# A change to a kernel

A Trainium2 kernel in raw Bass. Each change is traced through the code before it is run; then its result is given, and at the end why.

## The kernel

This version passes the check below. Parts that the changes do not touch are left out, as marked.

~~~python
from contextlib import ExitStack
import numpy as np
import concourse.bass as bass
from concourse import mybir
F32, BF16, U8 = mybir.dt.float32, mybir.dt.bfloat16, mybir.dt.uint8
ALU, ACT, AX = mybir.AluOpType, mybir.ActivationFunctionType, mybir.AxisListType
B, S, D = 16, 56, 128
T = B * S
TT = T // 128
HALF = T // 2
BH = B // 2
L = 1500
KT, KN = 12, 125
H = 16
# ... lines 15 to 17 left out
BANK = 512
# ... lines 19 to 23 left out
QC = 2 * S
# ... lines 25 to 38 left out
    def __init__(self, sem, dims, step=1, base=0):
        self.sem, self.dims, self.step, self.base = sem, dims, step, base
# ... lines 41 to 47 left out
class Banks:
    def __init__(self, kern, name, banks, order):
        self.banks, n = banks, len(banks)
# ... lines 51 to 55 left out
        self.psum = kern.psum
# ... lines 57 to 60 left out
    def emptied(self, *key):
        return self.sems[self.index[key] % len(self.banks)]
# ... lines 63 to 67 left out
def half(a, c):
    return a[:, c * HALF:(c + 1) * HALF]
# ... lines 70 to 73 left out
def spread(cols, n):
    p, m = cols.shape
    return cols.unsqueeze(2).broadcast_to([p, m, n])
class Kernel:
    def __init__(self, nc, ctx, dr, out):
        self.nc, self.ctx, self.dr, self.out = nc, ctx, dr, out
        self.names, self.sems = {}, {}
        sb = lambda *a: self.sb(ctx, *a)
# ... lines 82 to 87 left out
        self.ident = sb("ident", [128, 128])
        self.ident_b = sb("ident_bf16", [128, 128], BF16)
# ... lines 90 to 95 left out
        self.psum = ctx.enter_context(nc.psum_tensor("psum", [128, 8, BANK], F32))
# ... lines 97 to 103 left out
        self.ln_rstd = self.events("ln_rstd", N_LN)
        self.ln_spread = self.events("ln_spread", N_LN, 2)
# ... lines 106 to 113 stand in the diff
            name = f"{name}_{self.names[name]}"
        return stack.enter_context(self.nc.sbuf_tensor(name, shape, dt))
# ... lines 116 to 118 left out
        sem, base = self.sems[name]
        self.sems[name] = (sem, base + count)
        return sem, base
    def events(self, name, *dims, step=1, base=0):
        sem, had = self.sem(name, base + step * int(np.prod(dims)))
        return Signal(sem, dims, step, had + base)
    def adaln(self, n, c):
        return [self.gb[:, n, k, c * BH:(c + 1) * BH] for k in range(2)]
class Setup:
# ... lines 128 to 134 left out
        self.done = k.events("adaln_done")
    def sync(self, e):
# ... lines 137 to 142 stand in the diff
        k = self.k
        e.memset(k.ident[:, :], 0.0)
# ... lines 145 to 147 left out
        e.affine_select(out=k.ident[:, :], in_=k.ident[:, :], compare_op=ALU.not_equal, fill=1.0,
                        base=0, pattern=[[-1, 128]], channel_multiplier=1)
# ... lines 150 to 155 stand in the diff
        e.wait_ge(self.arrived.sem, self.arrived())
        for g in range(2):
# ... lines 158 to 180 left out
def ln_tensor(e, k, n, src):
    for c in range(2):
        e.matmul(k.psum[:, c, 0:HALF], k.mean_w, half(src, c)).then_inc(k.ln_mean.sem, 1)
# ... lines 184 to 187 left out
        mm = e.matmul(k.psum[:, 4, i:i + 1], k.sq[:, i * 128:(i + 1) * 128], k.mean_w[:, 0:1])
# ... lines 189 to 191 left out
        mm = e.matmul(k.psum[:, 2 + i // 4, (i % 4) * 128:(i % 4 + 1) * 128],
                      k.stats[:, TT + i:TT + i + 1].broadcast_to([128, 128]), k.ident[:, :])
        if i in (3, TT - 1):
            mm.then_inc(k.ln_spread.sem, 1)
def ln_scalar(e, k, n):
# ... lines 197 to 200 left out
    e.activation(k.stats[:, 0:TT], k.psum[:, 4, 0:TT], ACT.Sqrt, bias=k.eps_col).then_inc(k.ln_std.sem, 1)
def ln_vector(e, k, n, src, dst, per_batch=None, per_feature=None):
    for c in range(2):
        e.wait_ge(k.ln_mean.sem, k.ln_mean(n, c))
        e.tensor_tensor(half(k.dev, c), half(src, c), k.psum[:, c, 0:HALF], ALU.subtract).then_inc(k.ln_dev.sem, 1)
    e.wait_ge(k.ln_std.sem, k.ln_std(n))
    e.reciprocal(k.stats[:, TT:2 * TT], k.stats[:, 0:TT]).then_inc(k.ln_rstd.sem, 1)
    plain = per_batch is None and per_feature is None
    for g, (lo, hi) in enumerate(((0, BANK), (BANK, T))):
# ... lines 210 to 222 left out
    if per_feature is not None:
        e.drain()
        for c in range(2):
            v = half(dst, c)
            e.tensor_scalar(v, v, per_feature[0], per_feature[1], ALU.mult, ALU.add).then_inc(k.ln_done.sem, 1)
def rows_tensor(e, k, n, src, m):
    for i in range(TT):
        tr = e.transpose(k.psum[0:m, i // 4, (i % 4) * 128:(i % 4 + 1) * 128], src[:, i, :], k.ident[:, :])
        if i in (3, TT - 1):
            tr.then_inc(k.rows_turned.sem, 1)
def rows_vector(e, k, n, dst, m):
# ... lines 234 to 239 stand in the diff
    mm.then_inc(k.tokens_scored.sem, 1)
class Experts:
    def __init__(self, k, stack, sems, items, gates, kind, extra=None, bias=None):
        self.k, self.items, self.gates, self.kind, self.extra, self.bias = k, items, gates, kind, extra, bias
# ... lines 244 to 246 left out
        self.spread = [k.sb(stack, f"gate_spread{i}", [128, HALF])[:, :] for i in range(4)]
        self.up0, self.act0, self.item0, self.gate0, self.down0 = sems.up, sems.act, sems.item, sems.gate, sems.down
# ... lines 249 to 252 left out
        for i, (c, ups, dws, gate) in enumerate(items):
# ... lines 254 to 268 left out
        sems.gate += len(keys)
# ... lines 270 to 274 left out
    def tensor(self, e):
        k, s = self.k, self.sems
        done = [0, 0]
        for i in range(len(self.items) + 2):
            if i < len(self.items):
                c, ups, _, gate = self.items[i]
# ... lines 281 to 286 left out
                for j, w in enumerate(ups):
# ... lines 288 to 297 stand in the diff
                for j, w in enumerate(downs):
# ... lines 299 to 305 left out
    def scalar(self, e):
        k, s = self.k, self.sems
        func = {"relu2": ACT.Relu, "relu": ACT.Relu, "gelu": ACT.Gelu, "silu": ACT.Silu}[self.kind]
        for i, (c, ups, _, gate) in enumerate(self.items):
            if self.first_of_gate[i]:
                g = self.gate_of[i]
                e.wait_ge(s.gate_spread.sem, s.gate_spread(self.gate0 + g))
                if g >= 4:
                    e.wait_ge(s.gated.sem, s.gated(self.item0 + self.end_of_gate[g - 4]))
                e.activation(self.spread[g % 4], k.psum[:, 6 + g % 2, 0:HALF], ACT.Copy).then_inc(s.gate_copied.sem, 1)
# ... lines 316 to 323 left out
        for i, (c, ups, _, gate) in enumerate(self.items):
# ... lines 325 to 361 left out
        self.up, self.act, self.item, self.gate, self.down = 0, 0, 0, 0, 0
        self.up_done = k.events("up_done", big)
        self.gate_spread = k.events("gate_spread_done", big)
# ... lines 365 to 370 left out
class GroupedExperts:
    E, G, TOPG = 64, 8, 4
    def __init__(self, k, sems, stage):
        self.k, self.stage = k, stage
        E, G = self.E, self.G
        with ExitStack() as st:
# ... lines 377 to 384 left out
            grid = lambda name, *shape: sb(name, [128, TT, *shape])
            self.score = grid("moe_score", E)[:, :, :]
            self.sfc = grid("moe_biased", E)[:, :, :]
# ... lines 388 to 390 left out
            self.keep = grid("moe_group_keep", G)[:, :, :]
# ... lines 392 to 404 stand in the diff
        self.gates_ready = k.events("moe_scores_ready")
        self.chosen = k.events("gates_ready")
    def sync(self, e):
        k, dr = self.k, self.k.dr
# ... lines 409 to 417 left out
    def tensor(self, e):
# ... lines 419 to 421 left out
        e.wait_ge(self.router_arrived.sem, self.router_arrived())
# ... lines 423 to 431 stand in the diff
        ln_scalar(e, k, LN_MOE)
        e.wait_ge(k.tokens_scored.sem, k.tokens_scored(0))
        e.activation(self.score, k.psum[:, 7, 0:TT * self.E].rearrange("p (t e) -> p t e", t=TT),
                     ACT.Sigmoid).then_inc(self.gates_ready.sem, 1)
        self.experts.scalar(e)
# ... lines 437 to 443 stand in the diff
        e.tensor_tensor(sfc, self.score, self.rb.unsqueeze(1).broadcast_to([128, TT, E]), ALU.add)
        e.drain()
        for i in range(TT):
            for g in range(G):
                e.max(self.top[:, i, g, :], sfc[:, i, g * 8:g * 8 + 8])
# ... lines 449 to 476 left out
        e.tensor_tensor(sfc, sfc, self.score, ALU.mult)
        e.drain()
        e.tensor_reduce(self.tot[:, 0, :], sfc, AX.X, ALU.add)
# ... lines 480 to 482 left out
        e.reciprocal(self.tot[:, 1, :], self.tot[:, 0, :])
# ... lines 484 to 491 stand in the diff
            e.tensor_tensor(half(k.x, c), k.psum[:, c, 0:HALF], half(k.x, c), ALU.add).then_inc(k.x_done.sem, 1)
def rank_first(e, first, src, mx, cand, cols, n):
    e.tensor_reduce(mx, src, AX.X, ALU.max)
    e.drain()
    e.tensor_tensor(cand, src, spread(mx, n), ALU.is_equal)
    e.drain()
    e.tensor_tensor(cand, cand, cols.unsqueeze(1).broadcast_to([128, TT, n]), ALU.mult)
# ... lines 499 to 502 left out
class ExpertChoice:
    E, CAP = 8, T // 8
    def __init__(self, k, sems, stage):
        self.k, self.stage = k, stage
        E = self.E
        with ExitStack() as st:
# ... lines 509 to 513 left out
            grid = lambda name: sb(name, [128, TT, E])[:, :, :]
            self.probs, self.sel, self.val, self.cand, self.hot = (grid(f"ec_{n}") for n in (
                "probs", "chosen", "value", "candidate", "expert"))
            self.tok = sb("ec_token", [128, 3, TT])
# ... lines 518 to 527 stand in the diff
        self.shifted = k.events("softmax_shifted")
        self.exped = k.events("softmax_exped")
# ... lines 530 to 532 left out
        self.gates_ready = k.events("gates_ready")
    def sync(self, e):
        k, dr = self.k, self.k.dr
# ... lines 536 to 540 left out
    def tensor(self, e):
        k, E = self.k, self.E
        e.wait_ge(k.x_done.sem, k.x_done(self.stage - 1, 1))
        ln_tensor(e, k, LN_EC, k.x)
        e.wait_ge(self.router_arrived.sem, self.router_arrived())
# ... lines 546 to 560 stand in the diff
        e.wait_ge(self.shifted.sem, self.shifted())
        e.activation(self.probs, self.probs, ACT.Exp).then_inc(self.exped.sem, 1)
        self.experts.scalar(e)
    def vector(self, e):
        k, E, tok, probs = self.k, self.E, self.tok, self.probs
        ln_vector(e, k, LN_EC, k.x, k.xn)
        lg = k.psum[:, 7, 0:TT * E].rearrange("p (t e) -> p t e", t=TT)
# ... lines 568 to 570 left out
        e.tensor_tensor(probs, lg, spread(tok[:, 0, :], E), ALU.subtract).then_inc(self.shifted.sem, 1)
        e.wait_ge(self.exped.sem, self.exped())
        e.tensor_reduce(tok[:, 0, :], probs, AX.X, ALU.add)
        e.drain()
# ... lines 575 to 581 stand in the diff
        for i in range(self.CAP // 8):
            e.max(self.m8, src)
            e.drain()
            e.match_replace(self.rows[(i + 1) % 2], self.m8, src, LOW)
            e.drain()
            src = self.rows[(i + 1) % 2]
        e.tensor_tensor(self.orig, src, self.orig, ALU.not_equal).then_inc(self.selected.sem, 1)
# ... lines 589 to 593 left out
        e.tensor_scalar(self.val, self.sel, -LOW, LOW, ALU.mult, ALU.add)
        e.drain()
        e.tensor_tensor(self.val, self.val, spread(tok[:, 2, :], E), ALU.mult)
        e.drain()
        e.tensor_tensor(self.val, self.val, probs, ALU.add)
# ... lines 599 to 606 stand in the diff
            e.tensor_tensor(half(k.x, c), k.psum[:, c, 0:HALF], half(k.x, c), ALU.add).then_inc(k.x_done.sem, 1)
class SparseMixer:
    E = 8
    def __init__(self, k, sems, stage):
        self.k, self.stage = k, stage
        E = self.E
        with ExitStack() as st:
# ... lines 614 to 619 left out
            grid = lambda name: sb(name, [128, TT, E])[:, :, :]
            self.sco, self.mag, self.fac, self.cand, self.hot, self.rest, self.ex, self.gate = (
# ... lines 622 to 632 stand in the diff
        self.scored = k.events("small_scored")
        self.sized = k.events("sm_sized")
        self.shifted = k.events("softmax_shifted", 2)
        self.exped = k.events("softmax_exped", 2)
        self.gates_ready = k.events("gates_ready")
    def sync(self, e):
        k, dr = self.k, self.k.dr
# ... lines 640 to 645 left out
    def tensor(self, e):
        k = self.k
        e.wait_ge(k.x_done.sem, k.x_done(self.stage - 1, 1))
        ln_tensor(e, k, LN_SM, k.x)
        e.wait_ge(self.router_arrived.sem, self.router_arrived())
# ... lines 651 to 659 stand in the diff
        e.wait_ge(self.scored.sem, self.scored())
        e.activation(self.mag, self.sco, ACT.Abs).then_inc(self.sized.sem, 1)
# ... lines 662 to 665 left out
    def vector(self, e):
        k, E = self.k, self.E
        sco, fac, ex, hot, mx, inv = self.sco, self.fac, self.ex, self.hot, self.mx, self.inv
        ln_vector(e, k, LN_SM, k.x, k.xn)
        e.wait_ge(k.tokens_scored.sem, k.tokens_scored(2))
        e.tensor_copy(sco, k.psum[:, 7, 0:TT * E].rearrange("p (t e) -> p t e", t=TT)).then_inc(self.scored.sem, 1)
        e.wait_ge(self.router_arrived.sem, self.router_arrived())
        e.wait_ge(self.sized.sem, self.sized())
        src = sco
        for j in range(2):
# ... lines 676 to 686 left out
            e.tensor_tensor(ex, src, spread(mx, E), ALU.subtract).then_inc(self.shifted.sem, 1)
# ... lines 688 to 694 left out
            if j == 0:
                e.tensor_tensor(self.gate, hot, spread(inv, E), ALU.mult)
                e.scalar_tensor_tensor(out=self.rest, in0=hot, scalar=LOW, in1=sco, op0=ALU.mult, op1=ALU.add)
                e.drain()
                src = self.rest
# ... lines 700 to 707 stand in the diff
            e.tensor_tensor(half(k.x, c), k.psum[:, c, 0:HALF], half(k.x, c), ALU.add).then_inc(k.x_done.sem, 1)
class FastFeedForward:
    DEPTH, LEAVES = 4, 16
    NODES = LEAVES - 1
    def __init__(self, k, sems, stage):
        self.k, self.stage = k, stage
        LEAVES, NODES = self.LEAVES, self.NODES
        with ExitStack() as st:
            sb = lambda *a: k.sb(st, *a)
            self.w1 = sb("fff_w1", [128, 3, LEAVES * 64])
            self.w2 = sb("fff_w2", [128, 3, LEAVES // 2, 128])
            self.b1 = sb("fff_b1", [128, 3, LEAVES // 2])
            self.b2 = sb("fff_b2", [LEAVES, 3, 128])
            self.nw = sb("fff_node_w", [128, 3 * NODES])[:, :]
# ... lines 722 to 728 stand in the diff
            self.pt = sb("fff_pt", [S, B, S])[:, :, :]
            self.vt = sb("fff_v_tokens", [S, B, 128])[:, :, :]
            self.stat = sb("fff_stat", [S, 3, B])
            self.experts = []
            for j in range(3):
                items = [(c, [self.w1[:, j, p * 128:(p + 1) * 128]], [self.w2[:, j, p, :]], p)
                         for p in range(LEAVES // 2) for c in range(2)]
# ... lines 736 to 746 stand in the diff
        self.v_copied = k.events("v_copied")
        self.shifted = k.events("softmax_shifted")
# ... lines 749 to 754 left out
        k, dr = self.k, self.k.dr
# ... lines 756 to 762 left out
    def tensor(self, e):
        k, psum = self.k, self.k.psum
# ... lines 765 to 768 left out
        e.wait_ge(k.ln_done.sem, k.ln_done(LN_FFF, 1))
        tokens_tensor(e, k, 3, self.nw, 3 * self.NODES)
# ... lines 771 to 780 stand in the diff
            self.experts[j].tensor(e)
        e.wait_ge(self.result_ready.sem, self.result_ready(2, 1))
# ... lines 783 to 785 left out
        for b in range(B):
            tr = e.transpose(psum[0:S, 4 + b // 4, (b % 4) * 128:(b % 4 + 1) * 128], of_batch(v, b), k.ident[:, :])
        tr.then_inc(self.v_turned.sem, 1)
        e.wait_ge(self.normed.sem, self.normed())
        for b in range(B):
            tr = e.transpose(psum[0:S, 2 + b // 8, (b % 8) * S:(b % 8 + 1) * S], self.p[:, b, :], k.ident[0:S, 0:S])
        tr.then_inc(self.p_turned.sem, 1)
# ... lines 793 to 795 left out
            mm = e.matmul(psum[:, b // 8, (b % 8) * S:(b % 8 + 1) * S], self.vt[:, b, :], self.pt[:, b, :])
        mm.then_inc(self.weighed.sem, 1)
# ... lines 798 to 803 stand in the diff
                e.wait_ge(self.result_ready.sem, self.result_ready(j - 1, 1))
            self.experts[j].scalar(e)
        e.wait_ge(self.v_turned.sem, self.v_turned())
        for g in range(4):
            cp = e.activation(self.vt[:, 4 * g:4 * g + 4, :], k.psum[0:S, 4 + g, :].rearrange("p (b d) -> p b d", b=4),
                              ACT.Copy)
        cp.then_inc(self.v_copied.sem, 1)
        e.wait_ge(self.shifted.sem, self.shifted())
        e.activation(self.p, self.p, ACT.Exp, scale=float(1.0 / np.sqrt(np.float32(D)))).then_inc(self.exped.sem, 1)
    def vector(self, e):
        k, path, bit, p, stat = self.k, self.path, self.bit, self.p, self.stat
        NODES, LEAVES = self.NODES, self.LEAVES
# ... lines 816 to 827 left out
        for d in range(self.DEPTH):
            n = 2 ** d
            here = bits[:, :, :, n - 1:2 * n - 1]
            nxt = path[d + 1][:, :, :, :].rearrange("p t j (n k) -> p t j n k", k=2)
            for j in range(3):
                e.tensor_tensor(nxt[:, :, j, :, 1], path[d][:, :, j, :], here[:, :, j, :], ALU.mult)
            e.drain()
            for j in range(3):
                op = e.tensor_tensor(nxt[:, :, j, :, 0], path[d][:, :, j, :], nxt[:, :, j, :, 1], ALU.subtract)
            if d + 1 < self.DEPTH:
# ... lines 838 to 844 stand in the diff
            for c in range(2):
# ... lines 846 to 859 left out
        e.tensor_tensor(p, p, spread(stat[:, 2, :], S), ALU.mult).then_inc(self.normed.sem, 1)
        e.wait_ge(self.p_turned.sem, self.p_turned())
        for c in range(2):
            cp = e.tensor_copy(self.pt[:, 8 * c:8 * c + 8, :],
                               k.psum[0:S, 2 + c, 0:HALF].rearrange("p (b s) -> p b s", s=S))
        cp.then_inc(self.p_copied.sem, 1)
# ... lines 866 to 874 left out
        self.turned = k.events("self_turned", B, 2)
# ... lines 876 to 889 left out
        mm = e.matmul(k.psum[:, b % 2, r * S:(r + 1) * S], query[:, r * 128:(r + 1) * 128], of_batch(keys, b))
    mm.then_inc(s.scored.sem, 1)
def self_turn_tensor(e, k, s, buf, b):
    p = buf.p[b % 3]
    e.wait_ge(s.normed.sem, s.normed(b))
    for i in range(R):
# ... lines 896 to 898 left out
        tr = e.transpose(k.psum[0:S, 2 + g, (i % 4) * 128:(i % 4 + 1) * 128], p[:, i, :], k.ident[:, :])
        if i in (3, R - 1):
            tr.then_inc(s.turned.sem, 1)
# ... lines 902 to 912 left out
        mm = e.matmul(k.psum[:, 7, 0:QC], table[:, h, :], buf.u[pair % 2][:, h, :], start=h == 0, stop=h == H - 1)
    mm.then_inc(s.projected.sem, 1)
def self_shift_vector(e, k, s, buf, b):
# ... lines 916 to 918 left out
    if b >= 3:
        e.wait_ge(s.turned.sem, s.turned(b - 3, 1))
    e.tensor_reduce(stat[:, 0, :], scores, AX.X, ALU.max)
    e.drain()
    e.tensor_tensor(p, scores, spread(stat[:, 0, :], S), ALU.subtract).then_inc(s.shifted.sem, 1)
def self_normalise_vector(e, k, s, buf, b):
# ... lines 925 to 930 left out
    e.tensor_tensor(p, p, spread(stat[:, 2, :], S), ALU.mult).then_inc(s.normed.sem, 1)
# ... lines 932 to 935 left out
def self_turn_scalar(e, k, s, buf, b):
    if b >= 2:
        e.wait_ge(s.weighed.sem, s.weighed(b - 2, 1))
    for g, (lo, hi) in enumerate(((0, BANK), (BANK, T))):
        e.wait_ge(s.turned.sem, s.turned(b, g))
        e.activation(buf.pt[b % 2][:, lo:hi], k.psum[0:S, 2 + g, 0:hi - lo], ACT.Copy).then_inc(s.pt_copied.sem, 1)
def self_gather(e, k, s, buf, b, c):
# ... lines 943 to 946 left out
    if c == 0:
        e.activation(o, i, ACT.Copy).then_inc(s.u_low.sem, 1)
# ... lines 949 to 953 left out
        self.sem, self.base = kern.sem(name, len(keys))
# ... lines 955 to 964 left out
QUARTER = HALF // 2
# ... lines 966 to 968 left out
class Block0:
# ... lines 970 to 1142 left out
    def stack_keys(self, e, s, c):
        n = 3 * s + c
        part, sem = self.k_part[n % 2], self.part_stacked[n % 2].sem
        dst = self.k_stack[s % 3]
# ... lines 1147 to 1149 left out
        for i, j in enumerate(K_PARTS):
            e.dma_start(dst[F2 * i:F2 * i + F2, :, c * 500:(c + 1) * 500], part[:, j, :]).then_inc(sem, 16)
# ... lines 1152 to 1161 left out
    def stack_queries(self, e, s):
        dst, sem = self.q_stack[s % 3], self.q_stacked[s % 3].sem
# ... lines 1164 to 1174 left out
        k, dr, side = self.k, self.k.dr, self.side
        sem = self.tables_arrived.sem
# ... lines 1177 to 1222 left out
    def score_tensor(self, e, s, kt, h):
        q, ks = self.q_stack[s % 3], self.k_stack[s % 3]
        if kt == 0 and h == 0:
            e.wait_ge(self.side.emptied("rows", s), self.side.after("rows", s))
# ... lines 1227 to 1257 left out
    def fixed_tensor(self, e, s, kt):
# ... lines 1259 to 1277 left out
        if 1 <= s <= NS and kt == 1:
# ... lines 1279 to 1281 left out
            for i in range(4):
                tr = e.transpose(side.bank(*key)[0:S, i * 128:(i + 1) * 128], self.acc[:, i * S:(i + 1) * S],
                                 k.ident[:, :])
            tr.then_inc(side.filled, 1)
        if 1 <= s <= NS and kt == 3:
# ... lines 1287 to 1289 left out
            e.transpose(side.bank(*key)[:, 0:S], self.o, k.ident[0:S, 0:S]).then_inc(side.filled, 1)
# ... lines 1291 to 1299 left out
        if 0 <= s + 1 < NS and kt == 10:
# ... lines 1301 to 1303 left out
            e.transpose(side.bank(*key)[0:1 + 3 * PAIRS, 0:QC // 2].bitcast(BF16), self.m_part,
                        k.ident_b[0:QC, 0:QC]).then_inc(side.filled, 1)
    def hidden(self, f):
        return self.qd[:, f // 2, (f % 2) * HALF:(f % 2 + 1) * HALF]
    def phase_tensor(self, e, ph, t):
# ... lines 1309 to 1355 left out
        for i, a in enumerate(T_SELF):
# ... lines 1357 to 1373 left out
            if t == a + 2:
                e.wait_ge(self.s_exped.sem, self.s_exped(ph, i))
                for g, (lo, hi) in enumerate(((0, 4), (4, R))):
                    key = ("st", ph, i, g)
                    e.wait_ge(side.emptied(*key), side.before(*key))
                    for r in range(lo, hi):
                        tr = e.transpose(side.bank(*key)[0:S, (r - lo) * 128:(r - lo + 1) * 128], self.sp[i % 2][:, r, :],
                                         k.ident[:, :])
                    tr.then_inc(side.filled, 1)
# ... lines 1383 to 1394 left out
            if t == a + 4:
# ... lines 1396 to 1398 left out
                for m in range(4):
                    tr = e.transpose(side.bank(*key)[0:S, m * 128:(m + 1) * 128], self.sacc[:, m * S:(m + 1) * S],
                                     k.ident[:, :])
                tr.then_inc(side.filled, 1)
            if t == a + 5:
# ... lines 1404 to 1406 left out
                e.transpose(side.bank(*key)[:, 0:S], self.so, k.ident[0:S, 0:S]).then_inc(side.filled, 1)
# ... lines 1408 to 1430 left out
    def max_parts_vector(self, e, s):
# ... lines 1432 to 1437 left out
        e.tensor_tensor(neg, neg, m[:, :, 0], ALU.subtract).then_inc(self.negated.sem, 1)
# ... lines 1439 to 1441 left out
        e.tensor_tensor(m[:, :, 2], neg, m[:, :, 1], ALU.subtract).then_inc(self.parts_ready.sem, 1)
# ... lines 1443 to 1477 left out
    def rows_vector(self, e, b):
        key = ("rows", b)
        rows = self.side.bank(*key)[0:1 + 3 * PAIRS, 0:QC // 2].bitcast(BF16)
        e.wait_ge(self.side.filled, self.side.at(*key))
        e.tensor_copy(self.q_stack[b % 3][ROWS:ROWS_ALL, :].rearrange("r (p c) -> r p c", p=PAIRS),
                      rows.unsqueeze(1).broadcast_to([1 + 3 * PAIRS, PAIRS, QC])).then_inc(self.side.emptied(*key), 1)
    def phase_vector(self, e, ph, t):
        k, side, c = self.k, self.side, SIDE_OF(ph)
        mlp, nxt = MLP_OF(ph), NEXT_OF(ph)
        for name, at in T_NORM.items():
            if (mlp if name == "mlp" else nxt) is None:
                continue
            if t == at:
# ... lines 1491 to 1493 left out
                e.tensor_tensor(half(k.dev, c), half(k.z, c), side.bank(*key)[:, 0:HALF], ALU.subtract).then_inc(
# ... lines 1495 to 1525 left out
        for i, a in enumerate(T_SELF):
            if t == a:
# ... lines 1528 to 1534 left out
                e.tensor_tensor(self.sp[i % 2], scores, spread(smax, S), ALU.subtract).then_inc(side.emptied(*key), 1)
            if t == a + 2:
# ... lines 1537 to 1540 left out
                e.tensor_copy(self.spt[i % 2][:, BANK:T], side.bank(*key)[0:S, 0:T - BANK]).then_inc(side.emptied(*key), 1)
# ... lines 1542 to 1583 left out
    def fixed_scalar(self, e, s, kt):
        side = self.side
        hi = {2: (s + 2, 1), 6: (s + 2, 2), 10: (s + 3, 0)}.get(kt)
# ... lines 1587 to 1732 left out
    def norm_gpsimd(self, e, name, ph, layer, h):
        k, c = self.k, SIDE_OF(ph)
        lo = c * HALF + h * QUARTER
# ... lines 1736 to 1774 left out
class CrossAttention:
    def __init__(self, k, st, name, n_s, step, turn_banks, own):
        self.k, self.n_s, self.step, self.own = k, n_s, step, own
# ... lines 1778 to 1782 left out
        sb = lambda *a: k.sb(st, *a)
# ... lines 1784 to 1853 left out
    def weigh_tensor(self, e, j):
# ... lines 1855 to 1857 left out
        def products(g):
            lo, m = self.groups[g]
# ... lines 1860 to 1872 left out
        for g, (lo, m) in enumerate(self.groups):
            rows = KN if lo < KT else S
            bk = turn.bank("p", j, g)
            e.wait_ge(turn.emptied("p", j, g), turn.before("p", j, g))
            for t in range(m):
                c0 = (lo + t) * KN
                tr = e.transpose(bk[0:rows, t * 128:(t + 1) * 128], self.p[j % 2][:, c0:c0 + rows], k.ident[:, :])
# ... lines 1880 to 1892 left out
    def weights_out(self, e, j, g):
        turn, (lo, m) = self.turn, self.groups[g]
        rows = KN if lo < KT else S
# ... lines 1896 to 1948 left out
    def gather_vector(self, e, j):
# ... lines 1950 to 1954 left out
        lo, hi = r * 128, (r + 1) * 128
        while lo < hi:
# ... lines 1957 to 1959 left out
            if q == 0 and hi - lo >= QC:
                nh = (hi - lo) // S
                m = nh * S
                cp = e.tensor_copy(u[:, h:h + nh, off:off + S], bk[:, at:at + m].rearrange("p (h q) -> p h q", q=S))
            else:
                cp = e.tensor_copy(u[:, h, off + q:off + q + m], bk[:, at:at + m])
# ... lines 1966 to 2004 left out
        self.q, self.q_fold, self.o_fold, self.bias_col, self.dst = q, q_fold, o_fold, bias_col, k.z
# ... lines 2006 to 2009 left out
        self.both = k.sb(st, "stat_mean_var", [KN, B, KT, 2])
# ... lines 2011 to 2051 left out
class Block1:
# ... lines 2053 to 2092 left out
        k, dr = self.k, self.k.dr
# ... lines 2094 to 2118 left out
    def tensor(self, e):
        k, s, side, psum, buf = self.k, self.ss, self.side, self.k.psum, self.buf
# ... lines 2121 to 2130 left out
        for i in range(B + 4):
# ... lines 2132 to 2141 left out
            if 0 <= i - 2 < B:
                key = ("v", i - 2)
                e.wait_ge(side.emptied(*key), side.before(*key))
                e.transpose(side.bank(*key)[0:S, 0:128], of_batch(k.xn, i - 2), k.ident[:, :]).then_inc(side.filled, 1)
# ... lines 2146 to 2179 left out
    def scalar(self, e):
# ... lines 2181 to 2187 left out
        for i in range(B + 4):
# ... lines 2189 to 2193 left out
            if 0 <= i - 2 < B:
# ... lines 2195 to 2198 left out
                e.activation(buf.v[b % 4], side.bank("v", b)[0:S, 0:128], ACT.Copy).then_inc(side.emptied("v", b), 1)
# ... lines 2200 to 2269 left out
class Block2Cross(CrossAttention):
    def __init__(self, k, st, q, q_fold, o_fold, latents, w_row, b_row):
        self.q, self.q_fold, self.o_fold, self.bias_col, self.dst = q, q_fold, o_fold, None, k.x
# ... lines 2273 to 2301 left out
    def key_tensor(self, e, b, c):
# ... lines 2303 to 2305 left out
        for t in range(4):
            tr = e.transpose(turn.bank(*key)[:, t * KN:(t + 1) * KN], self.ctx_v[b % 2][:, 4 * c + t, :],
                             self.k.ident[0:KN, 0:KN])
        tr.then_inc(turn.filled, 1)
    def key_out(self, e, b, c):
# ... lines 2311 to 2317 left out
        else:
            e.activation(o, i, ACT.Copy).then_inc(turn.emptied(*key), 1)
# ... lines 2320 to 2327 left out
    def norm_gpsimd(self, e, b, c):
# ... lines 2329 to 2332 left out
        e.tensor_tensor(part, part, self.b_row.unsqueeze(1).broadcast_to([KN, 4, 128]), ALU.add).then_inc(
# ... lines 2334 to 2357 left out
class Block2:
# ... lines 2359 to 2381 left out
        k, dr = self.k, self.k.dr
# ... lines 2383 to 2391 left out
    def tensor(self, e):
# ... lines 2393 to 2401 left out
        for g in range(4):
            for i in range(4):
                tr = e.transpose(k.psum[0:S, g, i * 128:(i + 1) * 128], of_batch(k.xn, 4 * g + i), k.ident[:, :])
            tr.then_inc(self.lat_turned.sem, 1)
# ... lines 2406 to 2422 left out
    def vector(self, e):
# ... lines 2424 to 2436 left out
        e.tensor_tensor(v, v, spread(k.cond, S), ALU.add).then_inc(self.lat_ready.sem, 1)
# ... lines 2438 to 2457 left out
class Slots:
# ... lines 2459 to 2462 left out
    DENSE = {"q": (0, (5, 6)), "q2": (1, (7, 0)), "bk": (2, (1, 2)), "v": (3, (5, 6)), "u": (4, (7, 0)),
# ... lines 2464 to 2492 left out
        self.turned = sig("slot_ctx_turned", 3, B, 3)
# ... lines 2494 to 2506 left out
        k, dr = self.k, self.k.dr
# ... lines 2508 to 2517 left out
    def dense_tensor(self, e, it, name, w, src):
        _, banks = self.DENSE[name]
        for c in range(2):
            e.matmul(self.k.psum[:, banks[c], 0:HALF], w, half(src, c)).then_inc(self.dense_mm.sem, 1)
    def dense_vector(self, e, it, name, dst, bias=None, plus=None):
        n, banks = self.DENSE[name]
# ... lines 2524 to 2535 left out
    def dense_scalar(self, e, it, name, dst, func=ACT.Copy, bias=None):
        n, banks = self.DENSE[name]
        for c in range(2):
# ... lines 2539 to 2542 left out
            e.activation(half(dst, c), self.k.psum[:, banks[c], 0:HALF], func, **kw).then_inc(self.dense_act.sem, 1)
# ... lines 2544 to 2547 left out
    def tensor(self, e):
        k, psum = self.k, self.k.psum
# ... lines 2550 to 2555 left out
        for it in range(3):
# ... lines 2557 to 2564 left out
            for i in range(B + 4):
                if i < B:
                    if it == 0:
                        e.wait_ge(self.ctx_ready.sem, self.ctx_ready(i))
                    for g in range(3):
# ... lines 2570 to 2573 left out
                        for t in range(4):
                            tr = e.transpose(psum[:, g, t * KN:(t + 1) * KN], self.xin[:, i, 4 * g + t, 0:128],
                                             k.ident[0:KN, 0:KN])
                        tr.then_inc(self.turned.sem, 1)
# ... lines 2578 to 2587 left out
                if i >= 4:
# ... lines 2589 to 2592 left out
                    e.transpose(psum[:, 6, 0:S], self.normed[b % 2], k.ident[0:S, 0:S]).then_inc(self.upd_turned.sem, 1)
# ... lines 2594 to 2615 left out
    def scalar(self, e):
# ... lines 2617 to 2620 left out
        for it in range(3):
# ... lines 2622 to 2624 left out
            for i in range(B + 4):
                if i < B:
                    if i >= 2:
                        e.wait_ge(self.scored.sem, self.scored(it, i - 2))
                    for g in (0, 2):
                        e.wait_ge(self.turned.sem, self.turned(it, i, g))
                        e.activation(self.x_t[i % 2][:, g * 500:(g + 1) * 500], k.psum[:, g, 0:500], ACT.Copy).then_inc(
                            self.t_act.sem, 1)
                if 1 <= i <= B:
                    b = i - 1
                    e.wait_ge(self.shifted.sem, self.shifted(it, b))
                    e.activation(self.at[b % 4], self.at[b % 4], ACT.Exp,
                                 scale=float(np.sqrt(np.float32(D)))).then_inc(self.exped.sem, 1)
                if i >= 4:
                    b = i - 4
                    e.wait_ge(self.upd_turned.sem, self.upd_turned(it, b))
                    e.activation(of_batch(self.upd, b), k.psum[:, 6, 0:S], ACT.Copy).then_inc(self.upd_copied.sem, 1)
# ... lines 2642 to 2644 left out
    def norm_context(self, e, b):
# ... lines 2646 to 2653 left out
        e.tensor_tensor(v, v, self.w_row.unsqueeze(1).broadcast_to([KN, KT, 128]), ALU.mult).then_inc(self.scaled.sem, 1)
    def vector(self, e):
        k, col, psum = self.k, self.col, self.k.psum
# ... lines 2657 to 2662 left out
        for it in range(3):
# ... lines 2664 to 2669 left out
            for i in range(B + 4):
                if i < B:
                    if i >= 2:
                        e.wait_ge(self.scored.sem, self.scored(it, i - 2))
                    e.wait_ge(self.turned.sem, self.turned(it, i, 1))
# ... lines 2675 to 2698 left out
            e.tensor_tensor(v, v, spread(k.cond, S), ALU.add).then_inc(self.z_ready.sem, 1)
# ... lines 2700 to 2704 left out
    def shift_vector(self, e, it, b):
# ... lines 2706 to 2716 left out
        e.tensor_tensor(a, a, spread(stat[:, 0, :], S), ALU.subtract).then_inc(self.shifted.sem, 1)
# ... lines 2718 to 2727 left out
    def gpsimd(self, e):
# ... lines 2729 to 2732 left out
        for b in range(B):
            v = self.xin[:, b, :, 0:128]
            e.wait_ge(self.scaled.sem, self.scaled(b))
            e.tensor_tensor(v, v, self.b_row.unsqueeze(1).broadcast_to([KN, KT, 128]), ALU.add).then_inc(
# ... lines 2737 to 2806 left out
PAIR_ORDER = np.arange(D).reshape(H // 2, 2, 2, D // H // 2).transpose(1, 3, 2, 0).reshape(D)
def rope_tables():
    half = D // H // 2
# ... lines 2810 to 2812 left out
    return (np.ascontiguousarray(np.tile(np.concatenate([c, c]), (H, 1))[PAIR_ORDER], dtype=np.float32),
            np.ascontiguousarray(np.tile(np.concatenate([-s, s]), (H, 1))[PAIR_ORDER], dtype=np.float32))
def layout(v):
# ... lines 2816 to 2839 left out
    for i in range(NL):
# ... lines 2841 to 2844 left out
        wk.append(np.stack([w("ck_w")[PAIR_ORDER].T, w("cv_w").T], axis=1))
        co.append(w("co_w").T[out_order])
        wm.append(np.concatenate([w("f1_w").T.reshape(D, 4, D), w("f2_w").T.reshape(4, 128, D).transpose(1, 0, 2)],
                                 axis=1))
        lb.append(np.concatenate([w("f1_b"), w("f2_b")]).reshape(5, 128).T)
    a["l0_wa"], a["l0_wk"], a["l0_co"], a["l0_wm"] = (c(np.stack(m)) for m in (wa, wk, co, wm))
# ... lines 2851 to 2856 stand in the diff
    a["moe_shared_up"] = c(v["L0_ffn_shared_up_w"])
# ... lines 2858 to 2899 left out
    dr = {n: nc.dram_tensor(f"in_{n}", a.shape, mybir.dt.from_np(a.dtype), kind="ExternalInput").ap()
          for n, a in arrays.items()}
# ... lines 2902 to 2905 left out
~~~

## The check

Each version is built for the chip and then run in the instruction-level simulator with its race detector on. The run must end, and the outputs must be finite and agree with the reference within bounds. A version can fail by a data race, a semaphore race, a deadlock, NaN or inf, wrong values, a read of memory that it has not written, or a refusal by the build. The simulator fills memory that was never written with NaN and refuses most reads of bytes that still belong to an earlier tile. The race detector takes semaphore waits and drains, with what follows from them, as order. Queue order serves between TensorE's matmuls and transposes, except in the row-tile case below; on another engine it does not order a compute instruction's write after an earlier compute instruction's read, whatever the distance. It also counts as data races, when nothing orders them, two engines on one PSUM bank and 32-partition quadrant, reads included; two matmuls from different row tiles of one tiling mode into one bank and quadrant; and two Pool instructions in which different Q7 cores both read or both write the same 16 partitions, the cores being counted from each operand's start partition. A wait on an engine's compute instruction covers its earlier compute instructions. Most reads of SBUF or PSUM bytes last written under another tensor's name are refused, padding included.

## Change 1, to the kernel above

~~~diff
--- before.py
+++ after.py
@@ -106,8 +106,12 @@
         self.ln_done = self.events("ln_done", N_LN, 2)
         self.x_done = self.events("x_done", 8, 2)
         self.tokens_scored = self.events("tokens_scored", 4)
-        self.rows_turned = self.events("rows_turned", 7, 2)
-        self.rows_copied = self.events("rows_copied", 7, 2)
+        self.rows_turned = self.events("rows_turned", 8, 2)
+        self.rows_copied = self.events("rows_copied", 8, 2)
+        self.gate_select = sb("gate_select", [24, 8], BF16)[:, :]
+        self.gate_select32 = sb("gate_select_f32", [24, 8])[:, :]
+        self.select_arrived = self.events("gate_select_arrived", step=16)
+        self.select_ready = self.events("gate_select_ready")
     def sb(self, stack, name, shape, dt=F32):
         self.names[name] = self.names.get(name, 0) + 1
         if self.names[name] > 1:
@@ -137,6 +141,7 @@
         k = self.k
         e.dma_start(k.x, k.dr["xT"]).then_inc(k.in_arrived.sem, 16)
         e.dma_start(k.cond, k.dr["condT"]).then_inc(k.in_arrived.sem, 16)
+        e.dma_start(k.gate_select32, k.dr["gate_select"]).then_inc(k.select_arrived.sem, 16)
         e.dma_start(self.w, k.dr["adaln_w"]).then_inc(self.arrived.sem, 16)
         e.dma_start(self.bcol, k.dr["adaln_b"]).then_inc(self.arrived.sem, 16)
     def gpsimd(self, e):
@@ -150,6 +155,8 @@
         e.drain()
         e.tensor_copy(k.ident_b[:, :], k.ident[:, :])
         e.drain().then_inc(k.consts_ready.sem, 1)
+        e.wait_ge(k.select_arrived.sem, k.select_arrived())
+        e.tensor_copy(k.gate_select, k.gate_select32).then_inc(k.select_ready.sem, 1)
     def tensor(self, e):
         k = self.k
         e.wait_ge(k.in_arrived.sem, k.in_arrived())
@@ -234,6 +241,25 @@
     for g, (lo, hi) in enumerate(((0, BANK), (BANK, T))):
         e.wait_ge(k.rows_turned.sem, k.rows_turned(n, g))
         e.tensor_copy(dst[:, lo:hi], k.psum[0:m, g, 0:hi - lo]).then_inc(k.rows_copied.sem, 1)
+def gate_parts_vector(e, parts, rest, gate):
+    e.tensor_copy(parts[:, :, 0, :], gate)
+    e.drain()
+    e.tensor_tensor(rest, gate, parts[:, :, 0, :], ALU.subtract)
+    e.drain()
+    e.tensor_copy(parts[:, :, 1, :], rest)
+    e.drain()
+    return e.tensor_tensor(parts[:, :, 2, :], rest, parts[:, :, 1, :], ALU.subtract)
+def part_rows_tensor(e, k, n, src, banks, turned):
+    m = src.shape[2]
+    for i in range(TT):
+        rows = k.psum[0:m, banks[i // 4], 0:256].bitcast(BF16)
+        tr = e.transpose(rows[:, (i % 4) * 128:(i % 4 + 1) * 128], src[:, i, :], k.ident_b[:, :])
+        if i in (3, TT - 1):
+            tr.then_inc(turned.sem, 1)
+def part_rows_vector(e, k, n, dst, m, banks, turned, copied):
+    for g, (lo, hi) in enumerate(((0, BANK), (BANK, T))):
+        e.wait_ge(turned.sem, turned(n, g))
+        e.tensor_copy(dst[:, lo:hi], k.psum[0:m, banks[g], 0:256].bitcast(BF16)[:, 0:hi - lo]).then_inc(copied.sem, 1)
 def tokens_tensor(e, k, n, w, cols):
     for i in range(TT):
         mm = e.matmul(k.psum[:, 7, i * cols:(i + 1) * cols], k.xn[:, i * 128:(i + 1) * 128], w)
@@ -288,10 +314,12 @@
                     e.matmul(self.up_bank(i, j), w, half(k.xn, c)).then_inc(s.up_done.sem, 1)
                 if self.first_of_gate[i]:
                     g = self.gate_of[i]
-                    lhsT, rhs = self.gates(gate, c)
                     if g >= 2:
                         e.wait_ge(s.gate_copied.sem, s.gate_copied(self.gate0 + g - 2))
-                    e.matmul(k.psum[:, 6 + g % 2, 0:HALF], lhsT, rhs).then_inc(s.gate_spread.sem, 1)
+                    products = self.gates(gate, c)
+                    for n, (lhsT, rhs) in enumerate(products):
+                        mm = e.matmul(k.psum[:, 6 + g % 2, 0:HALF], lhsT, rhs, start=n == 0, stop=n == len(products) - 1)
+                    mm.then_inc(s.gate_spread.sem, 1)
             if i >= 2:
                 c, _, downs, _ = self.items[i - 2]
                 e.wait_ge(s.gated.sem, s.gated(self.item0 + i - 2))
@@ -392,13 +420,16 @@
             self.m8 = grid("moe_top8", 8)
             self.rep = grid("moe_replaced", E)
             self.tot = sb("moe_total", [128, 2, TT])
-            self.wide = sb("moe_expert_rows", [E, E * 64])[:, :]
-            self.comb = sb("moe_combine_rows", [E, T])[:, :]
+            self.wide = sb("moe_expert_rows", [128, E * 64], BF16)[:, :]
+            self.parts = sb("moe_gate_parts", [128, TT, 3, E], BF16)
+            self.comb = sb("moe_gate_rows", [128, T], BF16)[:, :]
+            self.comb_last = sb("moe_gate_rows_last", [E, T], BF16)[:, :]
             items = [(c, [self.up_w[:, p * 128:(p + 1) * 128]], [self.down_w[:, p, :]], p)
                      for p in range(E // 2) for c in range(2)]
             items += [(c, [self.sh_up[:, p * 128:(p + 1) * 128]], [self.sh_down[:, p, :]], None)
                       for p in range(2) for c in range(2)]
-            gates = lambda p, c: (self.wide[:, p * 128:(p + 1) * 128], half(self.comb, c))
+            gates = lambda p, c: [(self.wide[:, p * 128:(p + 1) * 128], half(self.comb, c)),
+                                  (self.wide[0:E, p * 128:(p + 1) * 128], half(self.comb_last, c))]
             self.experts = Experts(k, st, sems, items, gates, "relu2")
         self.router_arrived = k.events("router_arrived", step=48)
         self.weights_arrived = k.events("weights_arrived", step=64)
@@ -423,9 +454,11 @@
         e.wait_ge(k.ln_done.sem, k.ln_done(LN_MOE, 1))
         tokens_tensor(e, k, 0, self.rw, self.E)
         e.wait_ge(self.chosen.sem, self.chosen())
-        rows_tensor(e, k, 0, self.sfc, self.E)
+        parts = self.parts[:, :, :, :].rearrange("p t j e -> p t (j e)")
+        part_rows_tensor(e, k, 0, parts[:, :, 0:128], (0, 1), k.rows_turned)
+        part_rows_tensor(e, k, 1, parts[:, :, 128:192], (2, 3), k.rows_turned)
         e.wait_ge(self.weights_arrived.sem, self.weights_arrived())
-        e.wait_ge(k.rows_copied.sem, k.rows_copied(0, 1))
+        e.wait_ge(k.rows_copied.sem, k.rows_copied(1, 1))
         self.experts.tensor(e)
     def scalar(self, e):
         k = self.k
@@ -437,7 +470,8 @@
     def vector(self, e):
         k, E, G, sfc, gs = self.k, self.E, self.G, self.sfc, self.gs
         e.wait_ge(k.x_done.sem, k.x_done(self.stage - 1, 1))
-        e.tensor_copy(self.wide.rearrange("p (e i) -> p e i", e=E), spread(k.ident[0:E, 0:E], 64))
+        for n in (0, E):
+            e.tensor_copy(self.wide[n:n + E, :].rearrange("p (e i) -> p e i", e=E), spread(k.ident[n:n + E, n:n + E], 64))
         ln_vector(e, k, LN_MOE, k.x, k.xn)
         e.wait_ge(self.router_arrived.sem, self.router_arrived())
         e.wait_ge(self.gates_ready.sem, self.gates_ready())
@@ -484,8 +518,11 @@
         e.drain()
         e.tensor_tensor(sfc, sfc, spread(self.tot[:, 1, :], E), ALU.mult)
         e.drain()
-        e.tensor_scalar(sfc, sfc, 2.5, None, ALU.mult).then_inc(self.chosen.sem, 1)
-        rows_vector(e, k, 0, self.comb, E)
+        e.tensor_scalar(sfc, sfc, 2.5, None, ALU.mult)
+        e.drain()
+        gate_parts_vector(e, self.parts, self.rep[:, :, :], sfc).then_inc(self.chosen.sem, 1)
+        part_rows_vector(e, k, 0, self.comb, 128, (0, 1), k.rows_turned, k.rows_copied)
+        part_rows_vector(e, k, 1, self.comb_last, E, (2, 3), k.rows_turned, k.rows_copied)
         self.experts.vector(e)
         self.experts.wait_sums(e)
         for c in range(2):
@@ -518,10 +555,11 @@
             self.rows = [sb(f"ec_rows{i}", [E, T])[:, :] for i in range(2)]
             self.orig = sb("ec_rows_kept", [E, T])[:, :]
             self.m8 = sb("ec_top8", [E, 8])[:, :]
-            self.gate_rows = sb("ec_gate_rows", [E, T])[:, :]
+            self.parts = sb("ec_gate_parts", [128, TT, 3, E], BF16)
+            self.gate_rows = sb("ec_gate_rows", [3 * E, T], BF16)[:, :]
             items = [(c, [self.up_w[:, (2 * x + f) * 128:(2 * x + f + 1) * 128] for f in range(2)],
                       [self.down_w[:, 2 * x + f, :] for f in range(2)], x) for x in range(E) for c in range(2)]
-            gates = lambda g, c: (k.ident[0:E, g:g + 1].broadcast_to([E, 128]), half(self.gate_rows, c))
+            gates = lambda g, c: [(k.gate_select[:, g:g + 1].broadcast_to([3 * E, 128]), half(self.gate_rows, c))]
             self.experts = Experts(k, st, sems, items, gates, "gelu")
         self.router_arrived = k.events("router_arrived", step=32)
         self.weights_arrived = k.events("weights_arrived", step=32)
@@ -546,15 +584,15 @@
         e.wait_ge(k.ln_done.sem, k.ln_done(LN_EC, 1))
         tokens_tensor(e, k, 1, self.wg, E)
         e.wait_ge(self.softmaxed.sem, self.softmaxed())
-        rows_tensor(e, k, 1, self.probs, E)
+        rows_tensor(e, k, 2, self.probs, E)
         e.wait_ge(self.selected.sem, self.selected())
         for i in range(TT):
             tr = e.transpose(k.psum[:, 6, i * E:(i + 1) * E], self.orig[:, i * 128:(i + 1) * 128], k.ident[0:E, 0:E])
         tr.then_inc(self.sel_turned.sem, 1)
         e.wait_ge(self.gates_ready.sem, self.gates_ready())
-        rows_tensor(e, k, 2, self.hot, E)
+        part_rows_tensor(e, k, 3, self.parts[:, :, :, :].rearrange("p t j e -> p t (j e)"), (0, 1), k.rows_turned)
         e.wait_ge(self.weights_arrived.sem, self.weights_arrived())
-        e.wait_ge(k.rows_copied.sem, k.rows_copied(2, 1))
+        e.wait_ge(k.rows_copied.sem, k.rows_copied(3, 1))
         self.experts.tensor(e)
     def scalar(self, e):
         ln_scalar(e, self.k, LN_EC)
@@ -575,7 +613,7 @@
         e.reciprocal(tok[:, 1, :], tok[:, 0, :])
         e.drain()
         e.tensor_tensor(probs, probs, spread(tok[:, 1, :], E), ALU.mult).then_inc(self.softmaxed.sem, 1)
-        rows_vector(e, k, 1, self.rows[0], E)
+        rows_vector(e, k, 2, self.rows[0], E)
         e.drain()
         e.tensor_copy(self.orig, self.rows[0])
         src = self.rows[0]
@@ -599,8 +637,10 @@
         e.drain()
         rank_first(e, self.hot, self.val, tok[:, 0, :], self.cand, self.down_count, E)
         e.drain()
-        e.tensor_tensor(self.hot, self.hot, probs, ALU.mult).then_inc(self.gates_ready.sem, 1)
-        rows_vector(e, k, 2, self.gate_rows, E)
+        e.tensor_tensor(self.hot, self.hot, probs, ALU.mult)
+        e.drain()
+        gate_parts_vector(e, self.parts, self.val, self.hot).then_inc(self.gates_ready.sem, 1)
+        part_rows_vector(e, k, 3, self.gate_rows, 3 * E, (0, 1), k.rows_turned, k.rows_copied)
         self.experts.vector(e)
         self.experts.wait_sums(e)
         for c in range(2):
@@ -622,11 +662,12 @@
                 grid(f"sm_{n}") for n in ("scores", "magnitude", "factor", "candidate", "onehot", "rest", "exp", "gate"))
             self.mx, self.mx2, self.sum, self.inv = (sb(f"sm_token_{n}", [128, TT])[:, :]
                                                      for n in ("max", "tmp", "sum", "inv"))
-            self.gate_rows = sb("sm_gate_rows", [E, T])[:, :]
+            self.parts = sb("sm_gate_parts", [128, TT, 3, E], BF16)
+            self.gate_rows = sb("sm_gate_rows", [3 * E, T], BF16)[:, :]
             cols = lambda w, x, f: w[:, (4 * x + f) * 128:(4 * x + f + 1) * 128]
             items = [(c, [cols(self.w1, x, f), cols(self.w3, x, f)], [self.w2[:, 4 * x + f, :]], x)
                      for x in range(E) for c in range(2) for f in range(4)]
-            gates = lambda g, c: (k.ident[0:E, g:g + 1].broadcast_to([E, 128]), half(self.gate_rows, c))
+            gates = lambda g, c: [(k.gate_select[:, g:g + 1].broadcast_to([3 * E, 128]), half(self.gate_rows, c))]
             self.experts = Experts(k, st, sems, items, gates, "silu")
         self.router_arrived = k.events("router_arrived", step=32)
         self.weights_arrived = k.events("weights_arrived", step=48)
@@ -651,9 +692,9 @@
         e.wait_ge(k.ln_done.sem, k.ln_done(LN_SM, 1))
         tokens_tensor(e, k, 2, self.wg, self.E)
         e.wait_ge(self.gates_ready.sem, self.gates_ready())
-        rows_tensor(e, k, 3, self.gate, self.E)
+        part_rows_tensor(e, k, 4, self.parts[:, :, :, :].rearrange("p t j e -> p t (j e)"), (0, 1), k.rows_turned)
         e.wait_ge(self.weights_arrived.sem, self.weights_arrived())
-        e.wait_ge(k.rows_copied.sem, k.rows_copied(3, 1))
+        e.wait_ge(k.rows_copied.sem, k.rows_copied(4, 1))
         self.experts.tensor(e)
     def scalar(self, e):
         ln_scalar(e, self.k, LN_SM)
@@ -700,8 +741,10 @@
             else:
                 e.tensor_tensor(hot, hot, spread(inv, E), ALU.mult)
                 e.drain()
-                e.tensor_tensor(self.gate, self.gate, hot, ALU.add).then_inc(self.gates_ready.sem, 1)
-        rows_vector(e, k, 3, self.gate_rows, E)
+                e.tensor_tensor(self.gate, self.gate, hot, ALU.add)
+                e.drain()
+        gate_parts_vector(e, self.parts, self.rest, self.gate).then_inc(self.gates_ready.sem, 1)
+        part_rows_vector(e, k, 4, self.gate_rows, 3 * E, (0, 1), k.rows_turned, k.rows_copied)
         self.experts.vector(e)
         self.experts.wait_sums(e)
         for c in range(2):
@@ -722,7 +765,8 @@
             self.nb = sb("fff_node_b", [128, 3 * NODES])[:, :]
             self.bit = sb("fff_bit", [128, TT, 3 * NODES])
             self.path = [sb(f"fff_path{d}", [128, TT, 3, 2 ** d]) for d in range(self.DEPTH + 1)]
-            self.wide = sb("fff_leaf_cols", [LEAVES, LEAVES * 64])[:, :]
+            self.wide = sb("fff_leaf_cols", [LEAVES, LEAVES * 64], BF16)[:, :]
+            self.leaf = [sb(f"fff_leaf_ones{j}", [LEAVES, T], BF16)[:, :] for j in range(3)]
             self.rows = [sb(f"fff_leaf_rows{j}", [LEAVES, T])[:, :] for j in range(3)]
             self.res = [sb(f"fff_{n}", [128, T])[:, :] for n in "qkv"]
             self.p = sb("fff_p", [S, B, S])[:, :, :]
@@ -736,11 +780,12 @@
                 with ExitStack() as s2:
                     self.experts.append(Experts(
                         k, s2, sems, items,
-                        lambda p, c, j=j: (self.wide[:, p * 128:(p + 1) * 128], half(self.rows[j], c)), "relu",
+                        lambda p, c, j=j: [(self.wide[:, p * 128:(p + 1) * 128], half(self.leaf[j], c))], "relu",
                         extra=(self.b2[:, j, :], self.rows[j], j), bias=lambda p, j=j: self.b1[:, j, p:p + 1]))
         self.router_arrived = k.events("router_arrived", step=32)
         self.weights_arrived = k.events("weights_arrived", step=64)
         self.routed = k.events("gates_ready")
+        self.leaf_copied = k.events("fff_leaf_copied", 3)
         self.result_ready = k.events("fff_result_ready", 3, 2)
         self.scored = k.events("small_scored")
         self.v_turned = k.events("v_turned")
@@ -771,10 +816,12 @@
         e.wait_ge(self.routed.sem, self.routed())
         for j in range(3):
             if j:
-                e.wait_ge(k.rows_copied.sem, k.rows_copied(3 + j, 1))
-            rows_tensor(e, k, 4 + j, self.path[self.DEPTH][:, :, j, :], self.LEAVES)
+                e.wait_ge(k.rows_copied.sem, k.rows_copied(4 + j, 1))
+                e.wait_ge(self.leaf_copied.sem, self.leaf_copied(j - 1))
+            rows_tensor(e, k, 5 + j, self.path[self.DEPTH][:, :, j, :], self.LEAVES)
         e.wait_ge(self.weights_arrived.sem, self.weights_arrived())
-        e.wait_ge(k.rows_copied.sem, k.rows_copied(6, 1))
+        e.wait_ge(k.rows_copied.sem, k.rows_copied(7, 1))
+        e.wait_ge(self.leaf_copied.sem, self.leaf_copied(2))
         for j in range(3):
             if j:
                 e.wait_ge(self.result_ready.sem, self.result_ready(j - 1, 1))
@@ -798,6 +845,11 @@
     def scalar(self, e):
         k = self.k
         ln_scalar(e, k, LN_FFF)
+        for j in range(3):
+            for g, (lo, hi) in enumerate(((0, BANK), (BANK, T))):
+                e.wait_ge(k.rows_turned.sem, k.rows_turned(5 + j, g))
+                cp = e.activation(self.leaf[j][:, lo:hi], k.psum[0:self.LEAVES, g, 0:hi - lo], ACT.Copy)
+            cp.then_inc(self.leaf_copied.sem, 1)
         e.wait_ge(self.weights_arrived.sem, self.weights_arrived())
         for j in range(3):
             if j:
@@ -838,7 +890,7 @@
                 e.drain()
         op.then_inc(self.routed.sem, 1)
         for j in range(3):
-            rows_vector(e, k, 4 + j, self.rows[j], LEAVES)
+            rows_vector(e, k, 5 + j, self.rows[j], LEAVES)
         for j in range(3):
             self.experts[j].vector(e)
             self.experts[j].wait_sums(e)
@@ -2851,6 +2903,7 @@
     a["l0_bias"] = c(np.stack(lb, axis=1))
     a["moe_router"] = c(v["L0_ffn_router_w"].T)
     a["moe_bias"] = c(v["L0_ffn_correction_bias"])
+    a["gate_select"] = np.tile(np.eye(8, dtype=np.float32), (3, 1))
     a["moe_lower"] = (np.arange(8)[None, :] < np.arange(8)[:, None]).astype(np.float32)
     a["moe_up"] = c(v["L0_ffn_up_w"].transpose(1, 0, 2).reshape(D, -1))
     a["moe_down"] = c(v["L0_ffn_down_w"].reshape(32, 128, D).transpose(1, 0, 2))
~~~

### Trace

1. The diff, in order.
 - Kernel: `rows_turned` and `rows_copied` grow from 7 to 8 keys by 2. New `gate_select` (bf16, [24, 8]), `gate_select32`, `select_arrived` (step 16) and `select_ready`.
 - Setup: a DMA into `gate_select32`; a Pool wait and cast at the end of `gpsimd`.
 - Helpers: `gate_parts_vector`, `part_rows_tensor`, `part_rows_vector`, with bf16 transposes into bitcast banks.
 - `Experts.tensor`: the gate spread becomes a list of products accumulated in bank 6 + g % 2.
 - GroupedExperts: `wide` [128, 4096] bf16, `parts`, `comb`, `comb_last`; keys 0 and 1; banks 0, 1 and 2, 3.
 - ExpertChoice: `parts`, 24-row `gate_rows`; keys 2 and 3.
 - SparseMixer: the same with key 4.
 - FastFeedForward: bf16 `wide`, `leaf[0..2]`, `leaf_copied` (3), keys 5 to 7; a new ScalarE loop reads banks 0 and 1.
 - Host: `gate_select` is an 8-wide identity tiled three times.

2. Key numbering. Used keys are 0, 1 (MoE), 2, 3 (EC), 4 (SM) and 5, 6, 7 (FFF). Each issues two increments, at i = 3 and i = 6, since TT = 896 / 128 = 7. The total is 16, equal to 8 by 2. Stages issue them in ascending order, so the values waited for are 1 to 16. Consistent.

3. Does `gate_select` have an ordered reader? Pool writes it with `e.tensor_copy(k.gate_select, k.gate_select32).then_inc(k.select_ready.sem, 1)`, after `wait_ge(k.select_arrived...)` for 16. The reader is TensorE in EC and SM through `k.gate_select[:, g:g + 1]`. `select_ready` is a new signal and no line of the diff waits on it. `consts_ready` is incremented by a drain placed before the cast, so it does not cover the write. A wait on a later Pool compute instruction, such as one from `norm_gpsimd` in Block0, would cover it through the rule that a wait on an engine's compute instruction covers its earlier compute instructions. The stage order and the Pool code between are left out. This stays a possible race, undecided from the printed lines.

4. Gate splitting. `parts[:, :, 0]` is bf16(gate), `rest` is gate minus it, part 1 is bf16(rest), part 2 is the remainder. Each read-after-write has a drain between. The last `tensor_tensor` carries the increment, covering earlier VectorE work. Three 8-bit significands carry about 24 bits, so the sum restores the fp32 gate. In MoE `rest` is `rep`, in EC `val`, in SM `self.rest`; each call comes after a drain that follows the gate's final write. Values hold.

5. Row layout in MoE. The view "p t (j e)" is 192 wide: columns 0:64 part 0, 64:128 part 1, 128:192 part 2. `wide[0:64]` gets ident[0:64, 0:64] spread by 64, and `wide[64:128]` gets ident[64:128, 64:128]. So rows e and 64 + e both select expert e, and `comb_last` meets `wide[0:E]`. For p = 0, columns 0:128 belong to experts 0 and 1, as before. For p = 31, columns 3968:4096 belong to experts 62 and 63. Correct.

6. PSUM bitcast. `k.psum[0:m, bank, 0:256].bitcast(BF16)` is 512 bf16 in 1024 bytes. i = 3 writes columns 384:512; i = 6 writes 256:384 of the second bank. hi - lo is 512, then 384. The Trainium skill's PSUM page says a 2-byte transpose writes aligned pairs in place when runs are even and start on 4 bytes; 128-element runs satisfy that. Source, identity and output are all bf16. VectorE may read bf16 from PSUM. Legal.

7. Does accumulation in bank 6 + g % 2 mix two row tiles? The first product has 128 rows and the second 64 rows starting at partition 0, so these are different tiling modes rather than two row tiles of one mode. start is true only for n = 0, stop only for the last. EC and SM have one product. For g = 2 the wait on `gate_copied` of g - 2 precedes the first product. The increment sits on the last product. No fault there.

8. MoE banks 2 and 3 were last read by VectorE in the LN; TensorE passes `chosen`, a later VectorE increment, before writing them. The new waits on `rows_copied(1, 1)`, `(3, 1)` and `(4, 1)` cover both copies of their final key and earlier VectorE work. Closed.

9. Space. MoE: wide 16384 to 8192, comb 3584 to 1792 + 1792, parts 2688 bytes: a shrink of 5504. FFF: wide 4096 to 2048, leaf adds 3 x 1792 = 5376: growth 3328. EC and SM: parts 336, gate rows shrink by 1792. The total cannot be formed from the printed lines, and the growth is small.

10. FFF, TensorE side. For j = 0, `rows_tensor(e, k, 5, ...)` writes psum[0:16, 0, ...] and psum[0:16, 1, ...], incrementing `rows_turned` at i = 3 and i = 6. For j = 1 it first waits on `rows_copied(5, 1)` and `leaf_copied(0)`, so both readers are finished before the overwrite. Before the experts it waits on `rows_copied(7, 1)` and `leaf_copied(2)`. Writer against readers is ordered.

11. FFF, the two readers against each other. ScalarE: `e.wait_ge(k.rows_turned.sem, k.rows_turned(5 + j, g))`, then `e.activation(self.leaf[j][:, lo:hi], k.psum[0:self.LEAVES, g, 0:hi - lo], ACT.Copy)`. VectorE in `rows_vector`: the same wait on `rows_turned(n, g)` with n = 5 + j, then `e.tensor_copy(dst[:, lo:hi], k.psum[0:m, g, 0:hi - lo])` with m = 16. Is there an order between them? For j = 0, g = 0 both wait for value 11 and both read bank 0, partitions 0 to 15, quadrant 0. ScalarE has no wait on `rows_copied`; VectorE has none on `leaf_copied`.

12. Could an indirect order close it? Only TensorE waits on `leaf_copied`, for the next j and, after j = 2, before the experts. VectorE's j = 0 copy depends only on `rows_turned`, incremented before those waits. ScalarE's j = 0 copy likewise. The same holds at j = 1 (values 13, 14) and j = 2 (15, 16). The pair is therefore unordered on every schedule. The Trainium skill's PSUM page gives ScalarE-read with VectorE-read on one bank and quadrant as a real collision, with wrong data read, and the check counts reads of two engines as a race.

13. Remaining FFF points. `leaf` values are path products of 0/1 bits, exact in bf16; `rows` stays fp32 for the b2 product. ScalarE's Copy to SBUF bf16 is legal, and its increment on g = 1 covers g = 0. No deadlock: TensorE's wait on `leaf_copied(j - 1)` needs only turns already issued, and ScalarE reaches the loop after `ln_scalar`, before any experts wait.

14. Weighing. The certain fault is the unordered pair of ScalarE and VectorE reads of banks 0 and 1 in FastFeedForward; the possible one is the unwaited `gate_select`, also a race on data. Nothing found refuses the build, alters values or blocks the queues. The forecast is a data race report, of the PSUM bank conflict sort.

Verdict before the run: it fails with a data race (chance of passing: 4 in 100).

### Result

The version failed with a data race.

~~~text
PsumBankConflict: PSUM bank conflict (core 0): Activation READ(psum) and the earlier DVE READ(psum) both use PSUM bank 0, partitions 0-31, and nothing orders them: the earlier instruction is DVE instruction #8603 and engine Activation is only synchronized with DVE instructions through #8602.
Prior Instruction I-71942 : DVE TensorCopy wait:S[rows_turned]>=11 out=[dt.float32@fff_leaf_rows0_set:[[896, 16], [1, 512]]] in=[dt.float32@psum_set:[[4096, 16], [1, 512]]]  update:S[rows_copied]++1
Current Instruction I-86818 : ACT Activation wait:S[rows_turned]>=11 out=[dt.bfloat16@fff_leaf_ones0_set:[[896, 16], [1, 512]]] in=[dt.float32@psum_set:[[4096, 16], [1, 512]], 0, 1, 0] func=ActivationFunctionType.Copy 
~~~

## Trying a fix

Step 11 found this pair: I-71942 fills `fff_leaf_rows0` on DVE, I-86818 fills `fff_leaf_ones0` on Activation, both from bank 0 after `rows_turned` >= 11, so DVE #8603 is unordered. ScalarE must wait for `rows_copied`. Step 3's unwaited `select_ready` is mended too, before its first TensorE reader.

~~~diff
--- before.py
+++ after.py
@@ -594,4 +594,5 @@
         e.wait_ge(self.weights_arrived.sem, self.weights_arrived())
         e.wait_ge(k.rows_copied.sem, k.rows_copied(3, 1))
+        e.wait_ge(k.select_ready.sem, k.select_ready())
         self.experts.tensor(e)
     def scalar(self, e):
@@ -848,5 +849,5 @@
         for j in range(3):
             for g, (lo, hi) in enumerate(((0, BANK), (BANK, T))):
-                e.wait_ge(k.rows_turned.sem, k.rows_turned(5 + j, g))
+                e.wait_ge(k.rows_copied.sem, k.rows_copied(5 + j, g))
                 cp = e.activation(self.leaf[j][:, lo:hi], k.psum[0:self.LEAVES, g, 0:hi - lo], ACT.Copy)
             cp.then_inc(self.leaf_copied.sem, 1)
~~~

ScalarE now reads each bank after VectorE's copy, which itself follows the transposes. VectorE's next read of that bank needs new transposes, held back by `leaf_copied`, so both directions are ordered and no cycle arises. `select_ready` depends only on a DMA and Pool's setup, so its wait ends early. No tensor or semaphore is added. The remaining risk is a fault that the first report hid. Chance of passing: 88 in 100.

The patched version passed the check.

The pass confirms that the `rows_copied` wait removes the reported conflict in the simulator; the patched version was not run on a chip. It cures the fault: ScalarE reads each bank only after VectorE's copy of it. After j = 2 no new transposes follow in this loop; there TensorE's wait on `leaf_copied(2)` before the experts holds back what it writes next. The patch gives up the overlap of the two copies of one bank. Ordering them the other way, with VectorE waiting for ScalarE, would serve too. No run tested the `select_ready` wait alone, so the need for it is not proven.

## Why change 1 failed

The deciding rule, given by the check and by the Trainium skill's PSUM page, is that two engines on one bank and quadrant with no order between them can collide, reads included. In the passing kernel that came before, only VectorE is shown reading these turned rows, so nothing had to order two readers.

A chip would be harmed too, whenever the two reads overlap: the PSUM page measured ScalarE-read with VectorE-read raising `PSUM_COLLISION` and mostly returning wrong data. This kernel on a chip: not run.

The trace in hindsight. Steps 11 and 12 decided it, and they hold. Recounted: keys 5 to 7 use values 11 to 16, the mixture stage shrinks by 5504 bytes and FastFeedForward grows by 3328. Step 3 rested on left-out Pool and stage lines and rightly stayed open. The patched version waits on `select_ready` before the experts of ExpertChoice, whose TensorE work comes before SparseMixer's by the order of the keys, so it lacks that doubt. Step 8's claim about who last read banks 2 and 3 also rests partly on left-out lines. Bitcast, accumulation and space are supported by the pass, which keeps those lines.

To carry over. When a second engine is given a copy of a PSUM result that another engine already evacuates, check for an order between the two readers themselves; a shared wait on the producer gives none, and on one bank and quadrant two reads by different engines collide when they overlap.
